# Windowed convolution, then non-local attention with batch norm and residual

A Trainium2 kernel in raw Bass, and a series of changes to it. Each change is traced through the code, then its result is given.

The kernel runs 16 images through a grouped windowed convolution and a softmax attention block. Matmul operands of most stages are split into a rounded high part and a remainder, and three products are summed in PSUM. The tensor engine walks each batch as projections, scores, transposes, `attend` and `output`, interleaved with the next image's convolution. The scalar engine rounds, exponentiates and evacuates, the vector engine splits, reduces and adds, the GpSimd engine normalizes softmax rows, and the sync engine loads and stores. Every engine has its own queue, and between engines counting semaphores alone order the shared SBUF buffers and the eight PSUM banks.

## The inputs

The reference program's inputs, by name, type and shape:

~~~text
x: float32 [16, 512, 32, 32]
L0_conv_w1: float32 [32, 64, 144]
L0_conv_b1: float32 [2048]
L0_conv_w2: float32 [32, 16, 64]
L0_conv_b2: float32 [512]
L1_conv_theta_w: float32 [128, 512]
L1_conv_theta_b: float32 [128]
L1_conv_phi_w: float32 [128, 512]
L1_conv_phi_b: float32 [128]
L1_conv_g_w: float32 [128, 512]
L1_conv_g_b: float32 [128]
L1_conv_w_w: float32 [512, 128]
L1_conv_w_b: float32 [512]
L1_conv_bn_gamma: float32 [512]
L1_conv_bn_beta: float32 [512]
L1_conv_bn_mean: float32 [512]
L1_conv_bn_var: float32 [512]
~~~

## The kernel

This version passes the check below.

~~~python
import concourse.bass as bass
from concourse import mybir
from contextlib import ExitStack
F32 = mybir.dt.float32
F32R = mybir.dt.float32r
ALU = mybir.AluOpType
ACT = mybir.ActivationFunctionType
AX = mybir.AxisListType
P = 128
BATCH, CHANNELS, SIDE = 16, 512, 32
PIXELS = SIDE * SIDE
PITCH = SIDE + 2
PADDED = PITCH * PITCH
BLOCKS = CHANNELS // P
HALF = PIXELS // 2
HALF_ROWS = SIDE // 2
HIDDEN, MODEL_CH, WINDOW = 64, 16, 144
MODELS = 32
GROUPS = BLOCKS
PAIRS = 4
SLOTS = 2 * GROUPS
GROUP_CHUNKS = 9
SHIFTS = [(0, 0)] + [(r, c) for r in (-1, 0, 1) for c in (-1, 0, 1) if (r, c) != (0, 0)]
QBLOCKS = PIXELS // P
QUARTER = 2 * P
QUARTERS = PIXELS // QUARTER
ROWS_HELD = 4
ARRIVAL = (1, 3, 0, 2)
BY_VECTOR = 2
BN_EPS = 1e-5
def conv_attention(nc, x, w1_rows, w2_t, proj_t, ww, per_channel, out):
    with ExitStack() as ctx:
        def sb(name, shape, dt=F32):
            return ctx.enter_context(nc.sbuf_tensor(name, shape, dt))
        def sem(name):
            return ctx.enter_context(nc.semaphore(name))
        xp = sb("xp", [P, BLOCKS, PADDED])
        xp_hi = sb("xp_hi", [P, BLOCKS, PADDED], F32R)
        xp_lo = sb("xp_lo", [P, BLOCKS, PADDED], F32R)
        x1 = sb("x1", [P, BLOCKS, PIXELS])
        x1_hi = sb("x1_hi", [P, BLOCKS, PIXELS], F32R)
        x1_lo = sb("x1_lo", [P, BLOCKS, PIXELS], F32R)
        hidden = sb("hidden", [P, PAIRS, HALF])
        w_first = sb("w_first", [P, GROUPS, PAIRS, HIDDEN])
        w_last = sb("w_last", [P, GROUPS, PAIRS, HIDDEN])
        w_mid_hi = sb("w_mid_hi", [P, GROUPS, PAIRS, P], F32R)
        w_mid_lo = sb("w_mid_lo", [P, GROUPS, PAIRS, P], F32R)
        w2s = sb("w2s", [P, GROUPS * PAIRS, 2 * MODEL_CH])
        wp_hi = sb("wp_hi", [P, 3, BLOCKS, P], F32R)
        wp_lo = sb("wp_lo", [P, 3, BLOCKS, P], F32R)
        ww_hi = sb("ww_hi", [P, CHANNELS], F32R)
        ww_lo = sb("ww_lo", [P, CHANNELS], F32R)
        tp_hi = sb("tp_hi", [P, 2, PIXELS], F32R)
        tp_lo = sb("tp_lo", [P, 2, PIXELS], F32R)
        g_hi = sb("g_hi", [P, QBLOCKS, P], F32R)
        g_lo = sb("g_lo", [P, QBLOCKS, P], F32R)
        probs = sb("probs", [P, 2, PIXELS])
        pt_hi = sb("pt_hi", [P, QBLOCKS, QUARTER], F32R)
        pt_lo = sb("pt_lo", [P, QBLOCKS, QUARTER], F32R)
        y_hi = sb("y_hi", [P, QUARTER], F32R)
        y_lo = sb("y_lo", [P, QUARTER], F32R)
        ident = sb("ident", [P, P])
        columns = sb("columns", [P, per_channel.shape[1]])
        b1s, b2s, pbs = columns[:, 0:16], columns[:, 16:20], columns[:, 20:23]
        bn = columns[:, 23:43].rearrange("p (v k) -> p v k", v=5)
        inv = sb("inv", [P, BLOCKS])
        shift = sb("shift", [P, BLOCKS])
        bn_a = sb("bn_a", [P, BLOCKS])
        bn_b = sb("bn_b", [P, BLOCKS])
        neg_max = sb("neg_max", [P, 2])
        row_sum = sb("row_sum", [P, ROWS_HELD])
        row_inv = sb("row_inv", [P, ROWS_HELD])
        hidden_halves = hidden[:, :, :].rearrange("p q n -> p (q n)").rearrange("p (s n) -> p s n", s=2)
        softmax_rows = [probs[:, 0, :], probs[:, 1, :], hidden_halves[:, 0, :], hidden_halves[:, 1, :]]
        g_t = hidden_halves[:, 1, :]
        def stage(n, a):
            whole = isinstance(n, int) and n == 0
            return softmax_rows[a if whole else min(a, 2)]
        mid_raw = x1[:, 0:2, :].rearrange("p k n -> p (k n)").rearrange("p (g q m) -> p g q m", g=GROUPS, q=PAIRS)
        wp_raw = x1[:, 2:4, :].rearrange("p k n -> p (k n)")[:, 0:3 * BLOCKS * P].rearrange(
            "p (w k o) -> p w k o", w=3, k=BLOCKS)
        ww_raw = x1[:, 3, PIXELS - BLOCKS * P:PIXELS].rearrange("p (k o) -> p k o", k=BLOCKS)
        ps = ctx.enter_context(nc.psum_tensor("ps", [P, 8, HALF], F32))
        BANK_T, BANK_Y, BANK_DX = 4, 6, 7
        Z_BANKS = (BANK_DX, BANK_Y)
        score_banks = [ps[:, 0:2, :], ps[:, 2:4, :]]
        def padded(t, k):
            return t[:, k, :].rearrange("p (h w) -> p h w", w=PITCH)
        def shifted(t, chunk, half):
            dr, dc = SHIFTS[chunk // BLOCKS]
            r0 = 1 + dr + HALF_ROWS * half
            return padded(t, chunk % BLOCKS)[:, r0:r0 + HALF_ROWS, 1 + dc:1 + dc + SIDE]
        def inside(t, k):
            return padded(t, k)[:, 1:1 + SIDE, 1:1 + SIDE]
        w_mid_loaded = sem("w_mid_loaded")
        w_l0_loaded = sem("w_l0_loaded")
        w_l1_loaded = sem("w_l1_loaded")
        borders_zero = sem("borders_zero")
        w_mid_zero = sem("w_mid_zero")
        weights_zero = sem("weights_zero")
        ident_zero = sem("ident_zero")
        ident_ready = sem("ident_ready")
        w_mid_rounded = sem("w_mid_rounded")
        w_mid_split = sem("w_mid_split")
        wp_rounded = sem("wp_rounded")
        wp_split = sem("wp_split")
        bn_step = sem("bn_step")
        var_ready = sem("var_ready")
        std_ready = sem("std_ready")
        ww_scaled = sem("ww_scaled")
        ww_transposed = sem("ww_transposed")
        ww_rounded = sem("ww_rounded")
        ww_split = sem("ww_split")
        x_loaded = [sem(f"x_loaded_{a}") for a in range(BLOCKS)]
        xp_copied = sem("xp_copied")
        xp_rounded = sem("xp_rounded")
        xp_split_odd = sem("xp_split_odd")
        xp_split_even = sem("xp_split_even")
        hidden_summed = sem("hidden_summed")
        hidden_ready = sem("hidden_ready")
        dx_summed = sem("dx_summed")
        x1_ready = sem("x1_ready")
        x1_rounded = sem("x1_rounded")
        x1_split = sem("x1_split")
        projected = sem("projected")
        proj_biased = sem("proj_biased")
        tp_split = sem("tp_split")
        scored = sem("scored")
        max_found = sem("max_found")
        exp_done = sem("exp_done")
        inv_done = sem("inv_done")
        normalized = sem("normalized")
        transposed = sem("transposed")
        t_rounded = sem("t_rounded")
        t_split = sem("t_split")
        y_summed = sem("y_summed")
        y_rounded = sem("y_rounded")
        y_split = sem("y_split")
        z_summed = sem("z_summed")
        out_added = sem("out_added")
        stored = [sem("stored_0"), sem("stored_1")]
        TH, PH, G = 0, 1, 2
        PROJECTIONS = [(0, TH), (0, PH), (0, G), (1, PH), (1, TH), (1, G)]
        TP_ORDER = [p for p in PROJECTIONS if p[1] != G]
        T_PER = 2 * (QBLOCKS + 1)
        block = ctx.enter_context(nc.Block())
        @block.sync
        def _(sp):
            def load_x(n, a):
                k = ARRIVAL[a]
                sp.dma_start(stage(n, a), x[n, k * P:(k + 1) * P, :]).then_inc(x_loaded[a], 16)
            def load_first_blocks(n):
                sp.wait_ge(transposed, (n - 1) * T_PER)
                load_x(n, 0)
                load_x(n, 1)
            def store_quarter(n, j):
                sp.wait_ge(out_added, n * 8 + 2 * j + 2)
                sp.dma_start(out[n, :, j * QUARTER:(j + 1) * QUARTER].rearrange("(k p) n -> p k n", p=P),
                             x1[:, :, j * QUARTER:(j + 1) * QUARTER]).then_inc(stored[j // 2], 16)
            def batch(n, has_next, has_second):
                if has_next:
                    sp.wait_ge(dx_summed, n * SLOTS + SLOTS)
                    load_x(n + 1, 2)
                    sp.wait_ge(xp_copied, (n + 1) * BLOCKS + 3)
                    load_x(n + 1, 3)
                for j in range(QUARTERS):
                    store_quarter(n, j)
                if has_second:
                    load_first_blocks(n + 2)
            load_x(0, 0)
            load_x(0, 1)
            rows = w1_rows.rearrange("(g r) d -> r g d", g=GROUPS)
            sp.wait_ge(w_mid_zero, 1)
            for q in range(PAIRS):
                at, cut = 2 * P * q, 32 * q + 16
                sp.dma_start(mid_raw[0:cut, :, q, 0:HIDDEN], rows[at + P:at + P + cut]).then_inc(w_mid_loaded, 16)
                sp.dma_start(mid_raw[cut:P, :, q, HIDDEN:P], rows[at + P + cut:at + 2 * P]).then_inc(w_mid_loaded, 16)
            load_x(0, 2)
            load_x(0, 3)
            sp.wait_ge(weights_zero, 1)
            for q in range(PAIRS):
                at = 2 * P * q
                sp.dma_start(w_first[32 * q:P, :, q, :], rows[at + 32 * q:at + P]).then_inc(w_l0_loaded, 16)
                sp.dma_start(w_last[0:32 * q + 32, :, q, :],
                             rows[at + 2 * P:at + 2 * P + 32 * q + 32]).then_inc(w_l0_loaded, 16)
            for half in range(2):
                sp.dma_start(w2s[half * HIDDEN:(half + 1) * HIDDEN, :, half * MODEL_CH:(half + 1) * MODEL_CH],
                             w2_t[half].rearrange("m d c -> d m c")).then_inc(w_l0_loaded, 16)
            sp.dma_start(columns[:, :], per_channel).then_inc(w_l0_loaded, 16)
            for w in range(3):
                sp.dma_start(wp_raw[:, w, :, :], proj_t[w].rearrange("(k p) o -> p k o", p=P)).then_inc(w_l1_loaded, 16)
            sp.dma_start(ww_raw, ww.rearrange("(k p) o -> p k o", p=P)).then_inc(w_l1_loaded, 16)
            sp.wait_ge(xp_copied, 2)
            load_x(1, 0)
            load_x(1, 1)
            with sp.Fori(0, BATCH - 2) as n:
                batch(n, True, True)
            batch(BATCH - 2, True, False)
            batch(BATCH - 1, False, False)
            for s in stored:
                sp.wait_ge(s, 16 * 2 * BATCH)
        W_MID_DMAS, W_L0_DMAS, W_L1_DMAS = 2 * PAIRS, 2 * PAIRS + 3, 4
        @block.tensor
        def _(pe):
            mm = nc.tensor.matmul
            def hidden_mid(n, s, q):
                half, grp = divmod(s, GROUPS)
                chunk = GROUP_CHUNKS * grp + 2 * q + 1
                if s > 0:
                    pe.wait_ge(hidden_ready, (n * SLOTS + s - 1) * PAIRS + q + 1)
                elif q < 2:
                    pe.wait_ge(xp_split_odd, n * BY_VECTOR + q + 1)
                mid_hi, mid_lo = w_mid_hi[:, grp, q, :], w_mid_lo[:, grp, q, :]
                for i, (w, image) in enumerate(((mid_hi, xp_hi), (mid_hi, xp_lo), (mid_lo, xp_hi))):
                    mm(ps[:, q, :], w, shifted(image, chunk, half), start=(i == 0), stop=False, skip_group_check=True)
            def hidden_ends(n, s, q):
                half, grp = divmod(s, GROUPS)
                chunk = GROUP_CHUNKS * grp + 2 * q
                if s == 0 and q == 0:
                    pe.wait_ge(xp_split_even, (n + 1) * (BLOCKS - BY_VECTOR))
                mm(ps[0:HIDDEN, q, :], w_first[:, grp, q, :], shifted(xp, chunk, half), start=False, stop=True,
                   skip_group_check=True)
                mm(ps[HIDDEN:P, q, :], w_last[:, grp, q, :], shifted(xp, chunk + 2, half), start=False, stop=True,
                   skip_group_check=True).then_inc(hidden_summed, 1)
            def dx(n, s):
                pe.wait_ge(hidden_ready, n * SLOTS * PAIRS + (s + 1) * PAIRS)
                if s > 0:
                    pe.wait_ge(x1_ready, n * SLOTS + s)
                elif not (isinstance(n, int) and n == 0):
                    pe.wait_ge(out_added, n * 8)
                for q in range(PAIRS):
                    last = mm(ps[32 * q:32 * q + 32, BANK_DX, :], w2s[:, (s % GROUPS) * PAIRS + q, :],
                              hidden[:, q, :], start=True, stop=True)
                last.then_inc(dx_summed, 1)
            def project(n, half, w):
                step = PROJECTIONS.index((half, w))
                bank = ps[:, BANK_T + step % 2, :]
                if step in (0, 3):
                    pe.wait_ge(x1_split, n * SLOTS + GROUPS * (half + 1))
                if step >= 2:
                    if PROJECTIONS[step - 2][1] == G:
                        pe.wait_ge(proj_biased, n * 6 + step - 1)
                    else:
                        pe.wait_ge(tp_split, n * 4 + TP_ORDER.index(PROJECTIONS[step - 2]) + 1)
                cols = slice(half * HALF, (half + 1) * HALF)
                for k in range(BLOCKS):
                    mm(bank, wp_hi[:, w, k, :], x1_hi[:, k, cols], start=(k == 0), stop=False)
                    mm(bank, wp_hi[:, w, k, :], x1_lo[:, k, cols], start=False, stop=False)
                    last = mm(bank, wp_lo[:, w, k, :], x1_hi[:, k, cols], start=False, stop=(k == BLOCKS - 1))
                last.then_inc(projected, 1)
            def scores(n, i):
                if i == 0:
                    pe.wait_ge(tp_split, n * 4 + 3)
                if i >= 2:
                    pe.wait_ge(exp_done, n * QBLOCKS + i - 1)
                rows = slice(i * P, (i + 1) * P)
                for half in range(2):
                    bank, cols = ps[:, 2 * (i % 2) + half, :], slice(half * HALF, (half + 1) * HALF)
                    mm(bank, tp_hi[:, TH, rows], tp_hi[:, PH, cols], start=True, stop=False)
                    mm(bank, tp_hi[:, TH, rows], tp_lo[:, PH, cols], start=False, stop=False)
                    last = mm(bank, tp_lo[:, TH, rows], tp_hi[:, PH, cols], start=False, stop=True)
                last.then_inc(scored, 1)
            def transpose(n, tau):
                for u in range(2):
                    if tau == 0:
                        src = g_t
                        if u == 0:
                            pe.wait_ge(tp_split, n * 4 + 4)
                        else:
                            pe.wait_ge(proj_biased, n * 6 + 6)
                    else:
                        if u == 0:
                            pe.wait_ge(normalized, n * QBLOCKS + tau)
                        pe.wait_ge(t_split, n * T_PER + 2 * (tau - 1) + u + 1)
                        src = softmax_rows[(tau - 1) % ROWS_HELD]
                    for v in range(4):
                        c = (4 * u + v) * P
                        last = nc.tensor.transpose(ps[:, BANK_T + u, v * P:(v + 1) * P], src[:, c:c + P], ident[:, :])
                    last.then_inc(transposed, 1)
            def attend(n, j):
                if j > 0:
                    pe.wait_ge(out_added, n * 8 + 2 * j)
                bank = ps[:, BANK_Y, 0:QUARTER]
                for m in range(QBLOCKS):
                    if m % 4 == 0:
                        pe.wait_ge(t_split, n * T_PER + 2 * (2 * j + 2) + m // 4 + 1)
                    mm(bank, g_hi[:, m, :], pt_hi[:, m, :], start=(m == 0), stop=False)
                    mm(bank, g_hi[:, m, :], pt_lo[:, m, :], start=False, stop=False)
                    last = mm(bank, g_lo[:, m, :], pt_hi[:, m, :], start=False, stop=(m == QBLOCKS - 1))
                last.then_inc(y_summed, 1)
            def output(n, j, v):
                if v == 0:
                    pe.wait_ge(y_rounded, n * QUARTERS + j + 1)
                    if j > 0:
                        pe.wait_ge(out_added, n * 8 + 2 * j - 1)
                places = [ps[:, Z_BANKS[v], e * QUARTER:(e + 1) * QUARTER] for e in range(2)]
                for e in range(2):
                    c = slice((2 * v + e) * P, (2 * v + e + 1) * P)
                    mm(places[e], ww_hi[:, c], y_hi[:, :], start=(e == 0), stop=False, skip_group_check=True)
                    mm(places[e], ww_lo[:, c], y_hi[:, :], start=False, stop=False, skip_group_check=True)
                if v == 0:
                    pe.wait_ge(y_split, n * QUARTERS + j + 1)
                for e in range(2):
                    c = slice((2 * v + e) * P, (2 * v + e + 1) * P)
                    last = mm(places[e], ww_hi[:, c], y_lo[:, :], start=False, stop=True, skip_group_check=True)
                last.then_inc(z_summed, 1)
            def image_slot(n, s):
                for q in range(PAIRS):
                    hidden_mid(n, s, q)
                hidden_ends(n, s, 0)
                dx(n, s - 1)
                for q in range(1, PAIRS):
                    hidden_ends(n, s, q)
            def batch(n, has_next):
                project(n, 0, TH)
                dx(n, SLOTS - 1)
                project(n, 0, PH)
                project(n, 0, G)
                project(n, 1, PH)
                project(n, 1, TH)
                scores(n, 0)
                project(n, 1, G)
                scores(n, 1)
                transpose(n, 0)
                for i in range(QBLOCKS):
                    j = i // 2
                    if i % 2 == 0:
                        if i + 2 < QBLOCKS:
                            scores(n, i + 2)
                        elif has_next:
                            hidden_mid(n + 1, 0, 0)
                            hidden_mid(n + 1, 0, 1)
                        if j > 0:
                            attend(n, j - 1)
                        transpose(n, i + 1)
                    else:
                        if j > 0:
                            output(n, j - 1, 0)
                        if i + 2 < QBLOCKS:
                            scores(n, i + 2)
                        elif has_next:
                            hidden_mid(n + 1, 0, 2)
                            hidden_mid(n + 1, 0, 3)
                        transpose(n, i + 1)
                        if j > 0:
                            output(n, j - 1, 1)
                if has_next:
                    hidden_ends(n + 1, 0, 0)
                    hidden_ends(n + 1, 0, 1)
                attend(n, QUARTERS - 1)
                if has_next:
                    hidden_ends(n + 1, 0, 2)
                    hidden_ends(n + 1, 0, 3)
                output(n, QUARTERS - 1, 0)
                output(n, QUARTERS - 1, 1)
                if has_next:
                    for s in range(1, SLOTS):
                        image_slot(n + 1, s)
            pe.wait_ge(w_l0_loaded, 16 * W_L0_DMAS)
            for q in range(PAIRS):
                pe.wait_ge(w_mid_split, 1)
                hidden_mid(0, 0, q)
            for q in range(PAIRS):
                hidden_ends(0, 0, q)
            for s in range(1, GROUPS):
                pe.wait_ge(w_mid_split, s + 1)
                image_slot(0, s)
            pe.wait_ge(ident_ready, 1)
            pe.wait_ge(ww_scaled, BLOCKS)
            for k in range(BLOCKS):
                last = nc.tensor.transpose(ps[:, BANK_Y, k * P:(k + 1) * P], ww_raw[:, k, :], ident[:, :])
            last.then_inc(ww_transposed, 1)
            for s in range(GROUPS, SLOTS):
                image_slot(0, s)
            pe.wait_ge(wp_split, 1)
            pe.wait_ge(ww_split, 1)
            with pe.Fori(0, BATCH - 1) as n:
                batch(n, True)
            batch(BATCH - 1, False)
        @block.scalar
        def _(act):
            activation = nc.scalar.activation
            def relu(n, s, q):
                act.wait_ge(hidden_summed, n * SLOTS * PAIRS + s * PAIRS + q + 1)
                if q == 0 and s > 0:
                    act.wait_ge(dx_summed, n * SLOTS + s)
                grp = s % GROUPS
                activation(hidden[:, q, :], ps[:, q, :], ACT.Relu,
                           bias=b1s[:, grp * PAIRS + q:grp * PAIRS + q + 1]).then_inc(hidden_ready, 1)
            def round_x1(n, s):
                half, grp = divmod(s, GROUPS)
                act.wait_ge(x1_ready, n * SLOTS + s + 1)
                cols = slice(half * HALF, (half + 1) * HALF)
                nc.scalar.copy(x1_hi[:, grp, cols], x1[:, grp, cols]).then_inc(x1_rounded, 1)
            def bias_projection(n, half, w):
                step = PROJECTIONS.index((half, w))
                act.wait_ge(projected, n * 6 + step + 1)
                cols = slice(half * HALF, (half + 1) * HALF)
                if step == G:
                    act.wait_ge(dx_summed, n * SLOTS + SLOTS)
                dst = g_t[:, cols] if w == G else tp_hi[:, w, cols]
                activation(dst, ps[:, BANK_T + step % 2, :], ACT.Identity,
                           bias=pbs[:, w:w + 1]).then_inc(proj_biased, 1)
            def exp_rows(n, i):
                act.wait_ge(max_found, n * QBLOCKS + i + 1)
                if i < 3:
                    act.wait_ge(xp_copied, last_x_copied(n, i))
                else:
                    act.wait_ge(transposed, n * T_PER + 2 * (i - ROWS_HELD) + 4)
                e = slice(i % ROWS_HELD, i % ROWS_HELD + 1)
                activation(softmax_rows[i % ROWS_HELD], score_banks[i % 2], ACT.Exp,
                           bias=neg_max[:, i % 2:i % 2 + 1], accum_out=row_sum[:, e]).then_inc(exp_done, 1)
            def last_x_copied(n, i):
                if isinstance(n, int) and n == BATCH - 1:
                    return BATCH * BLOCKS
                return (n + 1) * BLOCKS + (i + 1 if i < 2 else BLOCKS)
            def round_transposed(n, tau):
                for u in range(2):
                    act.wait_ge(transposed, n * T_PER + 2 * tau + u + 1)
                    src = ps[:, BANK_T + u, :].rearrange("p (m n) -> p m n", m=4)
                    if tau == 0:
                        dst = g_hi[:, 4 * u:4 * u + 4, :]
                    else:
                        if u == 0 and tau >= 3 and tau % 2 == 1:
                            act.wait_ge(y_summed, n * QUARTERS + (tau - 1) // 2)
                        c = (tau - 1) % 2 * P
                        dst = pt_hi[:, 4 * u:4 * u + 4, c:c + P]
                    nc.scalar.copy(dst, src).then_inc(t_rounded, 1)
            def round_y(n, j):
                act.wait_ge(y_summed, n * QUARTERS + j + 1)
                if j > 0:
                    act.wait_ge(z_summed, n * 8 + 2 * j)
                nc.scalar.copy(y_hi[:, :], ps[:, BANK_Y, 0:QUARTER]).then_inc(y_rounded, 1)
            def round_image(n, a):
                act.wait_ge(xp_copied, n * BLOCKS + a + 1)
                nc.scalar.copy(xp_hi[:, ARRIVAL[a], :], xp[:, ARRIVAL[a], :]).then_inc(xp_rounded, 1)
            def image_slot(n, s):
                relu(n, s, 0)
                round_x1(n, s - 1)
                for q in range(1, PAIRS):
                    relu(n, s, q)
            def batch(n, has_next):
                bias_projection(n, 0, TH)
                round_x1(n, SLOTS - 1)
                bias_projection(n, 0, PH)
                if has_next:
                    round_image(n + 1, 0)
                bias_projection(n, 0, G)
                if has_next:
                    round_image(n + 1, 1)
                bias_projection(n, 1, PH)
                if has_next:
                    round_image(n + 1, 2)
                bias_projection(n, 1, TH)
                if has_next:
                    round_image(n + 1, 3)
                exp_rows(n, 0)
                bias_projection(n, 1, G)
                round_transposed(n, 0)
                exp_rows(n, 1)
                for i in range(QBLOCKS):
                    j = i // 2
                    if i % 2 == 0 and j > 0:
                        if i + 2 < QBLOCKS:
                            exp_rows(n, i + 2)
                        round_y(n, j - 1)
                        round_transposed(n, i + 1)
                    else:
                        round_transposed(n, i + 1)
                        if i + 2 < QBLOCKS:
                            exp_rows(n, i + 2)
                if has_next:
                    relu(n + 1, 0, 0)
                    relu(n + 1, 0, 1)
                round_y(n, QUARTERS - 1)
                if has_next:
                    relu(n + 1, 0, 2)
                    relu(n + 1, 0, 3)
                    for s in range(1, SLOTS):
                        image_slot(n + 1, s)
            round_image(0, 0)
            act.wait_ge(w_mid_loaded, 16 * W_MID_DMAS)
            for grp in range(GROUPS):
                nc.scalar.copy(w_mid_hi[:, grp, :, :], mid_raw[:, grp, :, :]).then_inc(w_mid_rounded, 1)
                if grp < BLOCKS - 1:
                    round_image(0, grp + 1)
            act.wait_ge(w_l0_loaded, 16 * W_L0_DMAS)
            for q in range(PAIRS):
                relu(0, 0, q)
            act.wait_ge(w_l1_loaded, 16 * W_L1_DMAS)
            nc.scalar.copy(wp_hi[:, :, :, :], wp_raw).then_inc(wp_rounded, 1)
            act.wait_ge(var_ready, 1)
            nc.scalar.sqrt(bn_b[:, :], bn_a[:, :]).then_inc(std_ready, 1)
            nc.scalar.preload_act_table(ACT.Exp)
            for s in range(1, GROUPS):
                image_slot(0, s)
            act.wait_ge(ww_transposed, 1)
            nc.scalar.copy(ww_hi[:, :], ps[:, BANK_Y, :]).then_inc(ww_rounded, 1)
            for s in range(GROUPS, SLOTS):
                image_slot(0, s)
            with act.Fori(0, BATCH - 1) as n:
                batch(n, True)
            batch(BATCH - 1, False)
        @block.vector
        def _(dve):
            stt = nc.vector.scalar_tensor_tensor
            def sum_x1(n, s):
                half, grp = divmod(s, GROUPS)
                dve.wait_ge(dx_summed, n * SLOTS + s + 1)
                image = inside(xp, grp)[:, half * HALF_ROWS:(half + 1) * HALF_ROWS, :]
                stt(out=x1[:, grp, half * HALF:(half + 1) * HALF].rearrange("p (h w) -> p h w", w=SIDE),
                    in0=ps[:, BANK_DX, :].rearrange("p (h w) -> p h w", w=SIDE), scalar=b2s[:, grp:grp + 1],
                    in1=image, op0=ALU.add, op1=ALU.add).then_inc(x1_ready, 1)
            def split_x1(n, s):
                half, grp = divmod(s, GROUPS)
                cols = slice(half * HALF, (half + 1) * HALF)
                dve.wait_ge(x1_rounded, n * SLOTS + s + 1)
                nc.vector.tensor_tensor(x1_lo[:, grp, cols], x1[:, grp, cols], x1_hi[:, grp, cols].bitcast(F32),
                                        ALU.subtract).then_inc(x1_split, 1)
            def split_projection(n, half, w):
                step = PROJECTIONS.index((half, w))
                dve.wait_ge(proj_biased, n * 6 + step + 1)
                cols = slice(half * HALF, (half + 1) * HALF)
                stt(out=tp_lo[:, w, cols], in0=ps[:, BANK_T + step % 2, :], scalar=pbs[:, w:w + 1],
                    in1=tp_hi[:, w, cols].bitcast(F32), op0=ALU.add, op1=ALU.subtract).then_inc(tp_split, 1)
            def copy_image(n, a):
                dve.wait_ge(x_loaded[a], (n + 1) * 16)
                nc.vector.tensor_copy(inside(xp, ARRIVAL[a]), stage(n, a).rearrange("p (h w) -> p h w", w=SIDE)
                                      ).then_inc(xp_copied, 1)
            def split_image(n, a):
                k = ARRIVAL[a]
                dve.wait_ge(xp_rounded, n * BLOCKS + a + 1)
                nc.vector.tensor_tensor(xp_lo[:, k, :], xp[:, k, :], xp_hi[:, k, :].bitcast(F32),
                                        ALU.subtract).then_inc(xp_split_odd, 1)
            def find_max(n, i):
                dve.wait_ge(scored, n * QBLOCKS + i + 1)
                nc.vector.tensor_reduce(neg_max[:, i % 2:i % 2 + 1], score_banks[i % 2], op=ALU.max, axis=AX.XY,
                                        negate=True).then_inc(max_found, 1)
            def invert_sum(n, i):
                e = slice(i % ROWS_HELD, i % ROWS_HELD + 1)
                dve.wait_ge(exp_done, n * QBLOCKS + i + 1)
                nc.vector.reciprocal(row_inv[:, e], row_sum[:, e]).then_inc(inv_done, 1)
            def split_transposed(n, tau):
                for u in range(2):
                    dve.wait_ge(t_rounded, n * T_PER + 2 * tau + u + 1)
                    src = ps[:, BANK_T + u, :].rearrange("p (m n) -> p m n", m=4)
                    if tau == 0:
                        hi, lo = (t[:, 4 * u:4 * u + 4, :] for t in (g_hi, g_lo))
                    else:
                        c = (tau - 1) % 2 * P
                        hi, lo = (t[:, 4 * u:4 * u + 4, c:c + P] for t in (pt_hi, pt_lo))
                    nc.vector.tensor_tensor(lo, src, hi.bitcast(F32), ALU.subtract).then_inc(t_split, 1)
            def split_y(n, j):
                dve.wait_ge(y_rounded, n * QUARTERS + j + 1)
                nc.vector.tensor_tensor(y_lo[:, :], ps[:, BANK_Y, 0:QUARTER], y_hi[:, :].bitcast(F32),
                                        ALU.subtract).then_inc(y_split, 1)
            def add_out(n, j, v):
                dve.wait_ge(z_summed, n * 8 + 2 * j + v + 1)
                for e in range(2):
                    k = 2 * v + e
                    place = x1[:, k, j * QUARTER:(j + 1) * QUARTER]
                    last = stt(out=place, in0=ps[:, Z_BANKS[v], e * QUARTER:(e + 1) * QUARTER],
                               scalar=shift[:, k:k + 1], in1=place, op0=ALU.add, op1=ALU.add)
                last.then_inc(out_added, 1)
            def batch(n, has_next):
                split_projection(n, 0, TH)
                sum_x1(n, SLOTS - 1)
                split_x1(n, SLOTS - 1)
                if has_next:
                    dve.wait_ge(hidden_summed, (n + 1) * SLOTS * PAIRS)
                    copy_image(n + 1, 0)
                split_projection(n, 0, PH)
                if has_next:
                    copy_image(n + 1, 1)
                    split_image(n + 1, 0)
                    copy_image(n + 1, 2)
                split_projection(n, 1, PH)
                if has_next:
                    split_image(n + 1, 1)
                    copy_image(n + 1, 3)
                split_projection(n, 1, TH)
                find_max(n, 0)
                invert_sum(n, 0)
                split_transposed(n, 0)
                find_max(n, 1)
                for i in range(QBLOCKS):
                    j = i // 2
                    if i + 1 < QBLOCKS:
                        invert_sum(n, i + 1)
                    if i % 2 == 1 and j > 0:
                        add_out(n, j - 1, 0)
                    if i == 0:
                        split_transposed(n, i + 1)
                    if i + 2 < QBLOCKS:
                        find_max(n, i + 2)
                    if i % 2 == 0 and j > 0:
                        split_y(n, j - 1)
                    if i > 0:
                        split_transposed(n, i + 1)
                    if i % 2 == 1 and j > 0:
                        add_out(n, j - 1, 1)
                split_y(n, QUARTERS - 1)
                add_out(n, QUARTERS - 1, 0)
                add_out(n, QUARTERS - 1, 1)
                if has_next:
                    dve.wait_ge(stored[0], (n + 1) * 32)
                    for s in range(GROUPS):
                        sum_x1(n + 1, s)
                        split_x1(n + 1, s)
                    dve.wait_ge(stored[1], (n + 1) * 32)
                    for s in range(GROUPS, SLOTS - 1):
                        sum_x1(n + 1, s)
                        split_x1(n + 1, s)
            nc.vector.memset(mid_raw, 0.0).then_inc(w_mid_zero, 1)
            nc.vector.memset(w_first[:, :, :, :], 0.0)
            nc.vector.memset(w_last[:, :, :, :], 0.0)
            nc.vector.memset(w2s[:, :, :], 0.0).then_inc(weights_zero, 1)
            dve.wait_ge(borders_zero, 1)
            copy_image(0, 0)
            copy_image(0, 1)
            split_image(0, 0)
            def split_w_mid(grp):
                dve.wait_ge(w_mid_rounded, grp + 1)
                nc.vector.tensor_tensor(w_mid_lo[:, grp, :, :], mid_raw[:, grp, :, :],
                                        w_mid_hi[:, grp, :, :].bitcast(F32), ALU.subtract).then_inc(w_mid_split, 1)
            split_w_mid(0)
            split_image(0, 1)
            copy_image(0, 2)
            copy_image(0, 3)
            for grp in range(1, GROUPS):
                split_w_mid(grp)
            dve.wait_ge(wp_rounded, 1)
            nc.vector.tensor_tensor(wp_lo[:, :, :, :], wp_raw, wp_hi[:, :, :, :].bitcast(F32),
                                    ALU.subtract).then_inc(wp_split, 1)
            steps = [0]
            def chain(instruction):
                steps[0] += 1
                instruction.then_inc(bn_step, 1)
                dve.wait_ge(bn_step, steps[0])
            WB, GAMMA, BETA, MEAN, VAR = range(5)
            tt, ts = nc.vector.tensor_tensor, nc.vector.tensor_scalar
            dve.wait_ge(w_l0_loaded, 16 * W_L0_DMAS)
            dve.wait_ge(w_l1_loaded, 16 * W_L1_DMAS)
            ts(bn_a[:, :], bn[:, VAR, :], BN_EPS, None, ALU.add).then_inc(var_ready, 1)
            dve.wait_ge(std_ready, 1)
            chain(nc.vector.reciprocal(inv[:, :], bn_b[:, :]))
            chain(tt(bn_b[:, :], inv[:, :], inv[:, :], ALU.mult))
            chain(tt(bn_b[:, :], bn_b[:, :], bn_a[:, :], ALU.mult))
            chain(ts(bn_b[:, :], bn_b[:, :], -0.5, 1.5, ALU.mult, ALU.add))
            chain(tt(inv[:, :], inv[:, :], bn_b[:, :], ALU.mult))
            chain(tt(inv[:, :], inv[:, :], bn[:, GAMMA, :], ALU.mult))
            chain(tt(shift[:, :], bn[:, WB, :], bn[:, MEAN, :], ALU.subtract))
            chain(tt(shift[:, :], shift[:, :], inv[:, :], ALU.mult))
            chain(tt(shift[:, :], shift[:, :], bn[:, BETA, :], ALU.add))
            for k in range(BLOCKS):
                ts(ww_raw[:, k, :], ww_raw[:, k, :], inv[:, k:k + 1], None, ALU.mult).then_inc(ww_scaled, 1)
            for s in range(GROUPS - 1):
                sum_x1(0, s)
                split_x1(0, s)
            dve.wait_ge(ww_rounded, 1)
            tt(ww_lo[:, :], ps[:, BANK_Y, :], ww_hi[:, :].bitcast(F32), ALU.subtract).then_inc(ww_split, 1)
            for s in range(GROUPS - 1, SLOTS - 1):
                sum_x1(0, s)
                split_x1(0, s)
            with dve.Fori(0, BATCH - 1) as n:
                batch(n, True)
            batch(BATCH - 1, False)
        @block.gpsimd
        def _(pool):
            def normalize(n, i):
                pool.wait_ge(inv_done, n * QBLOCKS + i + 1)
                rows, e = softmax_rows[i % ROWS_HELD], slice(i % ROWS_HELD, i % ROWS_HELD + 1)
                nc.gpsimd.tensor_tensor(rows, rows, row_inv[:, e].to_broadcast([P, PIXELS]),
                                        ALU.mult).then_inc(normalized, 1)
            def split_image(n, a):
                k = ARRIVAL[a]
                pool.wait_ge(xp_rounded, n * BLOCKS + a + 1)
                nc.gpsimd.tensor_tensor(xp_lo[:, k, :], xp[:, k, :], xp_hi[:, k, :].bitcast(F32),
                                        ALU.subtract).then_inc(xp_split_even, 1)
            def batch(n, has_next):
                if has_next:
                    split_image(n + 1, 2)
                normalize(n, 0)
                normalize(n, 1)
                if has_next:
                    split_image(n + 1, 3)
                for i in range(2, QBLOCKS):
                    normalize(n, i)
            nc.gpsimd.memset(xp[:, :, :], 0.0).then_inc(borders_zero, 1)
            nc.gpsimd.memset(ident[:, :], 0.0).then_inc(ident_zero, 1)
            pool.wait_ge(ident_zero, 1)
            nc.gpsimd.affine_select(out=ident[:, :], in_=ident[:, :], compare_op=ALU.not_equal, fill=1.0, base=0,
                                    pattern=[[-1, P]], channel_multiplier=1).then_inc(ident_ready, 1)
            split_image(0, 2)
            split_image(0, 3)
            with pool.Fori(0, BATCH - 1) as n:
                batch(n, True)
            batch(BATCH - 1, False)
def kernel(x, L0_conv_w1, L0_conv_b1, L0_conv_w2, L0_conv_b2, L1_conv_theta_w, L1_conv_theta_b, L1_conv_phi_w,
           L1_conv_phi_b, L1_conv_g_w, L1_conv_g_b, L1_conv_w_w, L1_conv_w_b, L1_conv_bn_gamma, L1_conv_bn_beta,
           L1_conv_bn_mean, L1_conv_bn_var):
    import numpy as np
    import concourse.bacc as bacc
    from concourse.bass_utils import run_bass_kernel_spmd
    x = np.asarray(x)
    arrays = {
        "x": x.reshape(BATCH, CHANNELS, PIXELS),
        "w1_rows": np.asarray(L0_conv_w1).transpose(0, 2, 1).reshape(MODELS * WINDOW, HIDDEN),
        "w2_t": np.asarray(L0_conv_w2).transpose(0, 2, 1).reshape(MODELS // 2, 2, HIDDEN, MODEL_CH).transpose(1, 0, 2, 3),
        "proj_t": np.stack([np.asarray(w).T for w in (L1_conv_theta_w, L1_conv_phi_w, L1_conv_g_w)]),
        "ww": np.asarray(L1_conv_w_w),
        "per_channel": np.concatenate([np.asarray(v).reshape(-1, P) for v in (
            L0_conv_b1, L0_conv_b2, L1_conv_theta_b, L1_conv_phi_b, L1_conv_g_b, L1_conv_w_b, L1_conv_bn_gamma,
            L1_conv_bn_beta, L1_conv_bn_mean, L1_conv_bn_var)]).T,
    }
    arrays = {name: np.ascontiguousarray(a) for name, a in arrays.items()}
    nc = bacc.Bacc("TRN2", target_bir_lowering=False, num_devices=1)
    aps = {name: nc.dram_tensor(f"in_{name}", a.shape, mybir.dt.from_np(a.dtype), kind="ExternalInput").ap()
           for name, a in arrays.items()}
    out = nc.dram_tensor("out", (BATCH, CHANNELS, PIXELS), F32, kind="ExternalOutput").ap()
    conv_attention(nc, out=out, **aps)
    r = run_bass_kernel_spmd(nc, [{f"in_{name}": a for name, a in arrays.items()}], core_ids=[0])
    return r.results[0]["out"].reshape(x.shape)
~~~

## The check

Each version is built for the chip and then run in the instruction-level simulator with its race detector on. The run must end, and the outputs must be finite and agree with the reference within bounds. A version can fail by a data race (a PSUM bank conflict among them), a semaphore race, a deadlock, NaN or inf, wrong values, a read of memory that it has not written, or a refusal by the build. The simulator fills memory that was never written with NaN and refuses most reads of bytes that still belong to an earlier tile.

## Change 1, to the kernel above

~~~diff
--- before.py
+++ after.py
@@ -81,8 +81,7 @@
             "p (w k o) -> p w k o", w=3, k=BLOCKS)
         ww_raw = x1[:, 3, PIXELS - BLOCKS * P:PIXELS].rearrange("p (k o) -> p k o", k=BLOCKS)
         ps = ctx.enter_context(nc.psum_tensor("ps", [P, 8, HALF], F32))
-        BANK_T, BANK_Y, BANK_DX = 4, 6, 7
-        Z_BANKS = (BANK_DX, BANK_Y)
+        BANK_T, BANK_Y, BANK_Z = 4, 6, 7
         score_banks = [ps[:, 0:2, :], ps[:, 2:4, :]]
         def padded(t, k):
             return t[:, k, :].rearrange("p (h w) -> p h w", w=PITCH)
@@ -229,7 +228,7 @@
                 elif not (isinstance(n, int) and n == 0):
                     pe.wait_ge(out_added, n * 8)
                 for q in range(PAIRS):
-                    last = mm(ps[32 * q:32 * q + 32, BANK_DX, :], w2s[:, (s % GROUPS) * PAIRS + q, :],
+                    last = mm(ps[32 * q:32 * q + 32, BANK_Z, :], w2s[:, (s % GROUPS) * PAIRS + q, :],
                               hidden[:, q, :], start=True, stop=True)
                 last.then_inc(dx_summed, 1)
             def project(n, half, w):
@@ -279,7 +278,7 @@
                     last.then_inc(transposed, 1)
             def attend(n, j):
                 if j > 0:
-                    pe.wait_ge(out_added, n * 8 + 2 * j)
+                    pe.wait_ge(y_split, n * QUARTERS + j)
                 bank = ps[:, BANK_Y, 0:QUARTER]
                 for m in range(QBLOCKS):
                     if m % 4 == 0:
@@ -290,19 +289,15 @@
                 last.then_inc(y_summed, 1)
             def output(n, j, v):
                 if v == 0:
-                    pe.wait_ge(y_rounded, n * QUARTERS + j + 1)
-                    if j > 0:
-                        pe.wait_ge(out_added, n * 8 + 2 * j - 1)
-                places = [ps[:, Z_BANKS[v], e * QUARTER:(e + 1) * QUARTER] for e in range(2)]
+                    pe.wait_ge(y_split, n * QUARTERS + j + 1)
+                if j > 0 or v > 0:
+                    pe.wait_ge(out_added, n * 8 + 2 * j + v)
                 for e in range(2):
                     c = slice((2 * v + e) * P, (2 * v + e + 1) * P)
-                    mm(places[e], ww_hi[:, c], y_hi[:, :], start=(e == 0), stop=False, skip_group_check=True)
-                    mm(places[e], ww_lo[:, c], y_hi[:, :], start=False, stop=False, skip_group_check=True)
-                if v == 0:
-                    pe.wait_ge(y_split, n * QUARTERS + j + 1)
-                for e in range(2):
-                    c = slice((2 * v + e) * P, (2 * v + e + 1) * P)
-                    last = mm(places[e], ww_hi[:, c], y_lo[:, :], start=False, stop=True, skip_group_check=True)
+                    bank = ps[:, BANK_Z, e * QUARTER:(e + 1) * QUARTER]
+                    mm(bank, ww_hi[:, c], y_hi[:, :], start=True, stop=False)
+                    mm(bank, ww_hi[:, c], y_lo[:, :], start=False, stop=False)
+                    last = mm(bank, ww_lo[:, c], y_hi[:, :], start=False, stop=True)
                 last.then_inc(z_summed, 1)
             def image_slot(n, s):
                 for q in range(PAIRS):
@@ -509,7 +504,7 @@
                 dve.wait_ge(dx_summed, n * SLOTS + s + 1)
                 image = inside(xp, grp)[:, half * HALF_ROWS:(half + 1) * HALF_ROWS, :]
                 stt(out=x1[:, grp, half * HALF:(half + 1) * HALF].rearrange("p (h w) -> p h w", w=SIDE),
-                    in0=ps[:, BANK_DX, :].rearrange("p (h w) -> p h w", w=SIDE), scalar=b2s[:, grp:grp + 1],
+                    in0=ps[:, BANK_Z, :].rearrange("p (h w) -> p h w", w=SIDE), scalar=b2s[:, grp:grp + 1],
                     in1=image, op0=ALU.add, op1=ALU.add).then_inc(x1_ready, 1)
             def split_x1(n, s):
                 half, grp = divmod(s, GROUPS)
@@ -559,7 +554,7 @@
                 for e in range(2):
                     k = 2 * v + e
                     place = x1[:, k, j * QUARTER:(j + 1) * QUARTER]
-                    last = stt(out=place, in0=ps[:, Z_BANKS[v], e * QUARTER:(e + 1) * QUARTER],
+                    last = stt(out=place, in0=ps[:, BANK_Z, e * QUARTER:(e + 1) * QUARTER],
                                scalar=shift[:, k:k + 1], in1=place, op0=ALU.add, op1=ALU.add)
                 last.then_inc(out_added, 1)
             def batch(n, has_next):
@@ -581,22 +576,19 @@
                 split_projection(n, 1, TH)
                 find_max(n, 0)
                 invert_sum(n, 0)
+                find_max(n, 1)
                 split_transposed(n, 0)
-                find_max(n, 1)
                 for i in range(QBLOCKS):
                     j = i // 2
                     if i + 1 < QBLOCKS:
                         invert_sum(n, i + 1)
+                    if i + 2 < QBLOCKS:
+                        find_max(n, i + 2)
                     if i % 2 == 1 and j > 0:
                         add_out(n, j - 1, 0)
-                    if i == 0:
-                        split_transposed(n, i + 1)
-                    if i + 2 < QBLOCKS:
-                        find_max(n, i + 2)
                     if i % 2 == 0 and j > 0:
                         split_y(n, j - 1)
-                    if i > 0:
-                        split_transposed(n, i + 1)
+                    split_transposed(n, i + 1)
                     if i % 2 == 1 and j > 0:
                         add_out(n, j - 1, 1)
                 split_y(n, QUARTERS - 1)
~~~

The change puts both output halves in `BANK_Z`, replaces waits in `attend` and `output`, and moves `find_max` ahead of `split_transposed` and `add_out` on the vector engine. Two things are to be checked: whether every write of `BANK_Z` and `BANK_Y` follows the last read of what they held, and whether the vector order leaves no cycle with the waits of `scores`, `exp_rows` and `output`.

After the setup, `BANK_Y` now holds only the sums of `attend`, read by `round_y` and then by `split_y`, which waits for `y_rounded`. `y_split` at `n * QUARTERS + j` therefore follows both reads of quarter `j - 1`; for `j = 0` the tensor queue has already passed `ww_split` or the last `y_split` of the previous batch.

`BANK_Z` is read by two `add_out` calls a quarter, and `output` waits for `n * 8 + 2 * j + v`, every earlier call. `project(n, 1, PH)` has awaited `x1_split` at `n * 8 + 8`, which covers `sum_x1(n, 7)`; `dx(n, 0)` awaits `n * 8`. The second `start=True` clears status bits and no data, as the Trainium skill's "PSUM — Partial Sum Buffer" states.

`scores(n, 1)` awaits no `exp_done`. In pass `i`, `scores(n, i + 2)` needs `exp_rows(n, i)` and stands behind `transpose(n, i)`, whose splits precede vector pass `i - 1`. An odd pass also has `output(n, j - 1, 0)` ahead, needing `y_split` from pass `i - 1` and `out_added` from pass `i - 2`. An even pass has `output(n, j - 2, 1)`, needing `add_out(n, j - 2, 0)` from pass `i - 1`. No cycle closes.

Verdict: it passes the check.

Result: the version passed the check.

## Change 2, on top of change 1

This one passes the check and is taken as given; a later change starts from it.

~~~diff
--- before.py
+++ after.py
@@ -278,7 +278,7 @@
                     last.then_inc(transposed, 1)
             def attend(n, j):
                 if j > 0:
-                    pe.wait_ge(y_split, n * QUARTERS + j)
+                    pe.wait_ge(out_added, n * 8 + 2 * j)
                 bank = ps[:, BANK_Y, 0:QUARTER]
                 for m in range(QBLOCKS):
                     if m % 4 == 0:
@@ -451,14 +451,15 @@
                     round_image(n + 1, 3)
                 exp_rows(n, 0)
                 bias_projection(n, 1, G)
+                exp_rows(n, 1)
                 round_transposed(n, 0)
-                exp_rows(n, 1)
                 for i in range(QBLOCKS):
                     j = i // 2
-                    if i % 2 == 0 and j > 0:
+                    if i % 2 == 0:
                         if i + 2 < QBLOCKS:
                             exp_rows(n, i + 2)
-                        round_y(n, j - 1)
+                        if j > 0:
+                            round_y(n, j - 1)
                         round_transposed(n, i + 1)
                     else:
                         round_transposed(n, i + 1)
~~~

## Change 3, on top of change 2

~~~diff
--- before.py
+++ after.py
@@ -278,7 +278,7 @@
                     last.then_inc(transposed, 1)
             def attend(n, j):
                 if j > 0:
-                    pe.wait_ge(out_added, n * 8 + 2 * j)
+                    pe.wait_ge(y_split, n * QUARTERS + j)
                 bank = ps[:, BANK_Y, 0:QUARTER]
                 for m in range(QBLOCKS):
                     if m % 4 == 0:
~~~

The change makes `attend` for `j > 0` wait on `y_split` at `n * QUARTERS + j` instead of on `out_added`. Two things are to be checked: whether that count of `y_split` covers every read of `BANK_Y` that must precede the new sums, and whether `y_hi` and `y_lo` stay unchanged until the `output` matmuls of the earlier quarter have read them.

In the version it starts from, `BANK_Y` receives the sums of `attend`, while both halves of `output` go to `BANK_Z`. The sums have two readers: `round_y` copies them into `y_hi`, and `split_y` reads them after `dve.wait_ge(y_rounded, n * QUARTERS + j + 1)`. `split_y` adds one to `y_split` per quarter, so the count `n * QUARTERS + j` is completed by `split_y(n, j - 1)`, behind `round_y(n, j - 1)`. In PSUM `add_out` reads only `BANK_Z`. Both reads that matter precede the new sums. The wait adds no cycle, since `output(n, j - 1, 0)`, earlier on the tensor queue, has already passed the same count.

`attend` itself writes neither `y_hi` nor `y_lo`. `round_y(n, j)` waits for `z_summed` at `n * 8 + 2 * j`, and `output` gives two increments a quarter on its last matmul, so both halves of quarter `j - 1` have read `y_hi` and `y_lo`. `split_y(n, j)` waits for that `round_y`, which protects `y_lo`. `BANK_Z` keeps its own guard: `output(n, j, 0)` still waits for `out_added` at `n * 8 + 2 * j`.

Verdict: it passes the check.

Result: the version passed the check.

## Change 4, to the kernel above

~~~diff
--- before.py
+++ after.py
@@ -279,7 +279,7 @@
                     last.then_inc(transposed, 1)
             def attend(n, j):
                 if j > 0:
-                    pe.wait_ge(out_added, n * 8 + 2 * j)
+                    pe.wait_ge(y_split, n * QUARTERS + j)
                 bank = ps[:, BANK_Y, 0:QUARTER]
                 for m in range(QBLOCKS):
                     if m % 4 == 0:
~~~

The change makes `attend` for `j > 0` wait on `y_split` at `n * QUARTERS + j` instead of on `out_added` at `n * 8 + 2 * j`. Two things are to be checked: whether all `add_out` reads of `BANK_Y` as `Z_BANKS[1]` are ordered before `attend` writes it, and whether the `round_y` and `split_y` reads of the previous quarter are complete by then.

`Z_BANKS` is `(BANK_DX, BANK_Y)`, so `output(n, j - 1, 1)` leaves two 256-column results in bank 6, and `add_out(n, j - 1, 1)` reads them on the vector engine. `attend(n, j)` writes columns 0 to 255 of that bank. Take `n = 0`, `j = 1`. Ahead of the first matmul, `attend` waits for `y_split` at 1 and `t_split` at 9. The first was already passed in `output(0, 0, 0)`. The second is given by the first half of `split_transposed(0, 4)`. In vector pass 3 that half is followed by the second half and only then by `add_out(0, 0, 1)`. `scores(0, 6)` awaits only `exp_done`, so no tensor wait reaches `out_added` at 2.

The previous quarter's own reads hold: `split_y(0, 0)` waits for `y_rounded`, so `y_split` at 1 follows `round_y` and `split_y`.

The matmul with `start=True` can thus write bank 6 while `add_out` reads the result there. The Trainium skill's "PSUM — Partial Sum Buffer" calls access by two engines to one bank and quadrant at once a hardware error, and columns 0 to 255 are overwritten.

Verdict: it fails with a data race.

Result: the version failed with a data race.

~~~text
PsumBankConflict: PSUM bank conflict (core 0): PE WRITE(ps) and the earlier DVE READ(ps) both use PSUM bank 6, partitions 0-31, and nothing orders them: the earlier instruction is DVE instruction #81 and engine PE is only synchronized with DVE instructions through #79. Two engines may not access one 2048-byte PSUM bank within the same 32-partition quadrant at the same time, reads included and whether or not their bytes overlap (here partitions 0-127 on DVE and 0-127 on PE): the bank is one single-ported RAM per partition and the hardware does not arbitrate. On trn2 the NEFF runs to completion and NRT reports TRAINIUM_NC_ERROR_TYPE_PSUM_COLLISION (NRT_EXEC_COMPLETED_WITH_ERR, code 1004), a colliding read can return corrupted data and a colliding Activation or DVE write is mostly dropped; measured for every pairing of a PE write, an Activation read or write and a DVE read or write in one block, clean across quadrants and across banks. Order the two with a semaphore wait, or put them on different banks. (neuron-cc's scheduler fences such pairs, in a pass concourse does not run; Tile serializes the accesses to each PSUM bank.)
[cut]
~~~
